# A change to a kernel

A Trainium2 kernel in raw Bass. Each change is traced through the code before it is run; then its result is given, and at the end why.

## The inputs

From the reference program:

~~~python
kernel_name = 'mk_conv_attn_hybrid_d4_conv_nhwc96_r4_de6c17'
~~~

The reference program's inputs, by name, type and shape:

~~~text
x: float32 [32, 56, 56, 24]
L0_conv_ln1_g: float32 [24]
L0_conv_ln1_b: float32 [24]
L0_conv_wq: float32 [24, 24]
L0_conv_wk: float32 [24, 24]
L0_conv_wv: float32 [24, 24]
L0_conv_wo: float32 [24, 24]
L0_conv_bo: float32 [24]
L0_conv_w1: float32 [24, 96]
L0_conv_b1: float32 [96]
L0_conv_w2: float32 [96, 24]
L0_conv_b2: float32 [24]
L0_conv_ln2_g: float32 [24]
L0_conv_ln2_b: float32 [24]
L1_conv_ln_w: float32 [24]
L1_conv_ln_b: float32 [24]
L1_conv_w_in: float32 [24, 96]
L1_conv_b_in: float32 [96]
L1_conv_conv_w: float32 [3, 3, 48, 24]
L1_conv_conv_b: float32 [24]
L2_attn_w1: float32 [48, 24]
L2_attn_bn1_gamma: float32 [48]
L2_attn_bn1_beta: float32 [48]
L2_attn_bn1_mean: float32 [48]
L2_attn_bn1_var: float32 [48]
L2_attn_r: float32 [48, 48]
L2_attn_i: float32 [48, 48]
L2_attn_rb: float32 [48]
L2_attn_ib: float32 [48]
L2_attn_w2: float32 [24, 48]
L2_attn_bn2_gamma: float32 [24]
L2_attn_bn2_beta: float32 [24]
L2_attn_bn2_mean: float32 [24]
L2_attn_bn2_var: float32 [24]
L2_ffn_W1: float32 [96, 24]
L2_ffn_b1: float32 [96]
L2_ffn_W2: float32 [24, 96]
L2_ffn_b2: float32 [24]
L3_attn_w1: float32 [48, 24]
L3_attn_bn1_gamma: float32 [48]
L3_attn_bn1_beta: float32 [48]
L3_attn_bn1_mean: float32 [48]
L3_attn_bn1_var: float32 [48]
L3_attn_r: float32 [48, 48]
L3_attn_i: float32 [48, 48]
L3_attn_rb: float32 [48]
L3_attn_ib: float32 [48]
L3_attn_w2: float32 [24, 48]
L3_attn_bn2_gamma: float32 [24]
L3_attn_bn2_beta: float32 [24]
L3_attn_bn2_mean: float32 [24]
L3_attn_bn2_var: float32 [24]
L3_ffn_W1: float32 [96, 24]
L3_ffn_b1: float32 [96]
L3_ffn_W2: float32 [24, 96]
L3_ffn_b2: float32 [24]
~~~

## The kernel

This version passes the check below. Parts that the changes do not touch are left out, as marked.

~~~python
import numpy as np
from contextlib import ExitStack
import concourse.bass as bass
from concourse import mybir
from concourse.alu_op_type import AluOpType as ALU
F32 = mybir.dt.float32
F16 = mybir.dt.float16
F8 = mybir.dt.float8e5
ACT = mybir.ActivationFunctionType
AX = mybir.AxisListType
B, HW, C = 32, 56, 24
NTOK = HW * HW
QI = 4
NQ = B // QI
RW = 32
WS, SHIFT, NH, DH = 7, 3, 3, 8
L = WS * WS
NW = HW // WS
# ... lines 19 to 21 left out
CI = 48
TR = 8
TT = TR * HW
NT = HW // TR
# ... lines 26 to 37 left out
PADW = HW + 2
KEEP = [("center", 128), ("variance", 128), ("hmask", 3), ("wo", 128),
# ... lines 40 to 49 left out
    at, out = 0, {}
# ... lines 51 to 54 left out
KEEP_AT, KEEP_N = offsets(KEEP)
RAW_AT, RAW_N = offsets(RAW)
RAW_LOADED = RAW_AT["w2"][0]
LN_WIN1, LN_WIN2, LN_CONV, LN_FIRST = 0, 1, 2, 7
def LN_MIX(l):
# ... lines 60 to 80 stand in the diff
                order.append((LN_FFN(l), s))
            if l == 0 and 0 <= s - 2 < NT:
                order.append((LN_MIX(1), s - 2))
            if l == 1 and s < NW:
                order.append((LN_WIN1, s))
    return order
LN_ORDER = _tile_order()
LN_N = len(LN_ORDER)
LN_AT = {t: k for k, t in enumerate(LN_ORDER)}
LN_AT.update({(LN_FIRST, i): i - NW for i in range(NW)})
def ln_count(q, k):
# ... lines 92 to 97 stand in the diff
    which, i = LN_ORDER[k] if k >= 0 else (LN_FIRST, k + NW)
    if which == LN_FIRST:
# ... lines 100 to 125 stand in the diff
def query_bank(u):
    return 6 if u else 5
def key_bank(u):
    return 7 if u else 4
# ... lines 130 to 166 left out
def build_kernel(nc, x, keep, raw, g2, g4, out, nq=NQ):
    ctx = ExitStack()
    with ctx:
        def sb(name, shape, dt=F32):
            return ctx.enter_context(nc.sbuf_tensor(name, shape, dt))
        def sem(name):
            return ctx.enter_context(nc.semaphore(name))
        keep_sb = sb("keep_sb", [128, KEEP_N])
        g2_sb = sb("g2_sb", [120, HALF, 3 * HW])
        turns = sb("turns", [121, 2, 2 * HW])
        terms = sb("terms", [121, 2, 2, CI])
        piece = sb("piece", [121, 2, CHUNK, 2 * HW])
        f1_all = nc.dram_tensor("f1_all", (2, 121, CI * 2 * HW), F32, kind="Internal").ap()
        spike = sb("spike", [128, 1])
        g4_sb = sb("g4_sb", [122, HW, 2, HW])
        clip = sb("clip", [112, 2])
# ... lines 183 to 191 stand in the diff
        ident = sb("ident", [128, 128])
        spread = sb("spread", [128, 128])
        w1 = sb("w1", [128, HID])
        w2 = sb("w2", [HID, RW])
        wconv = sb("wconv", [128, 9, RW])
        mix1 = sb("mix1", [128, 2, QI * CI])
        mix2 = sb("mix2", [YR, 2, 2 * RW])
        ffn1 = sb("ffn1", [128, 2, HC, 128], F8)
        ffn2 = sb("ffn2", [128, 2, HC, 128], F8)
        fb8 = sb("fb8", [128, 2 * (HC + 1)], F8)
        fb = sb("fb", [128, 2 * (HC + 1)])
        bn_bias = sb("bn_bias", [128, 2])
        area_hz = sb("area_hz", [128, 2 * NTOK + 64 * PAIR])
        area_ty = sb("area_ty", [128, HW * PAIR + NTOK + HW * 64])
# ... lines 206 to 208 left out
        ps = ctx.enter_context(nc.psum_tensor("ps", [128, 8, 512], F32))
        def K(name):
            at, n = KEEP_AT[name]
            return keep_sb[:, at:at + n]
# ... lines 213 to 215 left out
        xhc = xh[:, :].rearrange("p (w h) -> p w h", h=64)
# ... lines 217 to 224 left out
        at = 0
        km, at = part(area_h, at, 2, NW, NH * L)
        qk, at = part(area_h, NTOK, 5, NW, PADL)
        qs, ks = qk[:, 0:2], qk[:, 2:5]
        mx, at = part(area_h, at, 2, 2 * NW * NH)
        mxt, at = part(area_h, at, 2, SIDE)
        assert at <= 2 * NTOK
        qm, at = part(area_t, 0, 3, NW, NH * L)
        pt, at = part(area_t, at, 2, 2, 6 * L)
        assert at <= HW * PAIR
        osb, at = part(area_y, 0, 2, TW)
        osn, at = part(area_y, at, 2, TW)
        lns, at = part(area_y, at, TW)
        rec, at = part(area_y, at, TW)
        assert at <= NTOK
# ... lines 240 to 245 left out
        pad = area_t[:, 0:PADW * PADW].rearrange("p (h w) -> p h w", w=PADW)
        yc, at = [None, None], 0
        for g in range(GROUPS):
            yc[g], at = part(area_y, at, QI, CW[g])
        assert at <= NTOK
# ... lines 251 to 259 left out
        m29, at = part(area_t, 0, QI * CI)
        down, at = part(area_t, at, 2, 2 * RW)
        yy = area_h[:, 0:2 * NTOK].rearrange("p (g n) -> p g n", g=2)
        xq8 = area_t[:, 0:NTOK // 4].bitcast(F8)
        at = NTOK // 4
        a16 = area_t[:, at:at + HC * TT].bitcast(F16).rearrange("p (b m n) -> p b m n", b=2, m=HC)
        at += HC * TT
        r16 = area_t[:, at:at + HC * TT // 2].bitcast(F16).rearrange("p (m n) -> p m n", m=HC)
        at += HC * TT // 2
        hq8 = area_t[:, at:at + HC * TT // 2].bitcast(F8).rearrange("p (b m n) -> p b m n", b=2, m=HC)
        at += HC * TT // 2
        o16 = area_t[:, at:at + TT].bitcast(F16).rearrange("p (b n) -> p b n", b=2)
        at += TT
        p16 = area_t[:, at:at + TT // 2].bitcast(F16)
        assert at + TT // 2 <= HW * PAIR
# ... lines 275 to 277 left out
        su_pe, su_ve, su_sc = sem("setup_product"), sem("setup_vector"), sem("setup_root")
        centered, squared, var_made, logged, root, normed = (
            sem("centered"), sem("squared"), sem("variance_made"), sem("variance_logged"),
# ... lines 281 to 294 left out
        border, conved, neg_exped, log1ped, sigmoided, silued, conv_moved, conv_added = (
            sem("border_zeroed"), sem("conv_made"), sem("conv_negative_exp"), sem("conv_log"),
            sem("conv_sigmoid"), sem("silu_done"), sem("silu_at_its_image"), sem("conv_added"))
# ... lines 298 to 304 left out
            sem("mixer_kept_by_vector"))
        f_up, f_half, f_relu, f_hid, f_down, f_out, f_bias, ffn_added = (
            sem("ffn_up"), sem("ffn_up_half"), sem("ffn_relu"), sem("ffn_hidden"), sem("ffn_down"),
            sem("ffn_down_half"), sem("ffn_biased"), sem("ffn_added"))
# ... lines 309 to 314 stand in the diff
            sp.dma_start(area_h[:, 0:RAW_LOADED], raw[:, 0:RAW_LOADED]).then_inc(loaded, 16)
            sp.sem_inc(stored, 1)
            def load(q):
                sp.dma_start(xw[:, :], x[bass.ds(q, 1), :, :].rearrange("a p n -> (a p) n")
                             ).then_inc(x_loaded, 16)
            def store(q):
                for a, b in ((0, NT - 1), (NT - 1, NT)):
                    sp.wait_ge(ffn_added, q * 2 * NT + NT + b)
                    for j in range(QI):
                        sp.dma_start(out[bass.ds(q, 1), C * j:C * j + C, TT * a:TT * b].rearrange("a p n -> (a p) n"),
                                     xs[RW * j:RW * j + C, TT * a:TT * b]).then_inc(stored, 16)
# ... lines 326 to 394 left out
        def _(gp):
# ... lines 396 to 399 left out
            def ones_in_ring():
                gp.sem_inc(passed_gp, 1)
                for jj in range(2):
                    r = slice(64 * jj, 64 * jj + L)
# ... lines 404 to 407 left out
            gp.wait_ge(su_ve, N_SETUP_VE)
# ... lines 409 to 432 left out
            gp.tensor_scalar(back, back, -1.0, None, ALU.mult).then_inc(signs_made, 1)
            gp.wait_ge(signs_made, 3)
            whole = [121, CHUNK, 2 * HW]
            for n in range(2 * CI // CHUNK):
# ... lines 437 to 439 left out
                for u in range(2):
                    gp.tensor_tensor(
                        piece[:, u, :, :], terms[:, l, u, c0:c0 + CHUNK].unsqueeze(2).broadcast_to(whole),
                        turns[:, u, :].unsqueeze(1).broadcast_to(whole), ALU.mult).then_inc(table_made, 1)
# ... lines 444 to 449 left out
            def input_pads():
                gp.memset(xhc[:, 1:HW, HW:64], 0.0)
                gp.memset(xhc[:, 0, HW + 1:64], 0.0)
                gp.tensor_copy(xhc[:, 0, HW:HW + 1], spike[:, :]).then_inc(extra, 1)
            for q in range(nq):
                gp.wait_ge(attended, q * NW + NW)
                gp.sem_inc(passed_gp, 1)
                gp.memset(pad[:, 0:1, :], 0.0)
                gp.memset(pad[:, HW + 1:HW + 2, :], 0.0)
                gp.memset(pad[:, 1:HW + 1, 0:1], 0.0)
                gp.memset(pad[:, 1:HW + 1, HW + 1:HW + 2], 0.0).then_inc(border, 1)
                gp.wait_ge(stored, 1 + q * 32 * QI)
                xv = xw[:, :].rearrange("p (i w a b) -> p i a w b", w=NW, a=WS, b=WS)
                ov = xs[:, :].rearrange("p (h w) -> p h w", w=HW)
                for n_row, i in enumerate(MLP_ORDER):
                    gp.wait_ge(mlp_added, q * NW + n_row + 1)
                    gp.sem_inc(passed_gp, 1)
                    top = WS - SHIFT
                    rows = ((0, WS, WS * i + SHIFT),) if i < NW - 1 else (
                        (0, top, HW - top), (top, WS, 0))
                    cols = ((0, NW - 1, 0, WS, SHIFT), (NW - 1, NW, 0, top, HW - top),
                            (NW - 1, NW, top, WS, 0))
                    for a0, a1, h in rows:
# ... lines 473 to 492 left out
        def mixer_move(stage, j, n):
            bank = bank_of(n)
            if stage == ST_H:
                at = h1[0:121, 0:1, 4 * j:4 * j + 1]
                dst = bass.AP(at.tensor, at.offset, [*at.ap[0:1], [64, 2], [120, CI], [1, 4]])
                return dst, ps[0:121, bank, 0:4 * PAIR].rearrange("p (w a s) -> p a s w", a=2, s=CI)
            if stage == ST_F1:
                return (tt[0:120, :, :, 8 * j:8 * j + 8].rearrange("p r k (s g) -> p (r k) s g", g=2),
                        ps[0:120, bank:bank + 2, 0:TT].rearrange("p g (s n) -> p n s g", n=2 * HW))
            if stage == ST_F2:
                return (zz[j % 2][0:112, :, 0:HALF:HALF - 1].rearrange("p s k -> p k s"),
                        ps[0:112, bank, 0:2 * PAIR].rearrange("p (k s) -> p k s", k=2))
            if stage == ST_I1:
                c = 8 * (j // 2)
                return (vv[0:122, :, CI * (j % 2) + c:CI * (j % 2) + c + 8],
                        ps[0:122, bank, 0:TT].rearrange("p (s n) -> p n s", n=HW))
            return (yy[0:YR, :, :].rearrange("p g (h w) -> p (g h) w", w=HW)[:, :, 4 * j:4 * j + 4],
                    ps[0:YR, bank, 0:TT].rearrange("p (w h) -> p h w", h=2 * HW))
# ... lines 511 to 516 left out
        def _(act):
            act.wait_ge(su_ve, 1)
            act.activation(R("var"), R("var"), ACT.Sqrt).then_inc(su_sc, 1)
            def square(q, which, i):
                k = LN_AT[which, i]
                w = ln_width(which)
# ... lines 523 to 536 stand in the diff
                act.activation(rs[:, k % 2, 0:w], lv[:, k % 2, 0:w], ACT.Exp, scale=-0.5
                               ).then_inc(root, 1)
            def norm(q, which):
                for i in range(NW + 1):
                    if i < NW:
                        square(q, which, i)
                    if i >= 1:
                        invert(q, which, i - 1)
            def window_attention(q):
                for n in range(-8, STEPS + 4):
# ... lines 547 to 573 left out
                    if dw == 1 and 0 <= t - 1 < NW:
                        act.wait_ge(sum_spread, q * NW + t)
                        act.activation(lns, ps[:, 5, 0:TW], ACT.Ln).then_inc(sum_logged, 1)
# ... lines 577 to 579 left out
                        act.activation(rec, lns, ACT.Exp, scale=-1.0).then_inc(sum_inverted, 1)
                    if dw == 1 and 0 <= t + 1 < NW:
# ... lines 582 to 585 left out
                        act.activation(mxt[0:2 * NW * NH, u % 2, :], ps[0:2 * NW * NH, 6, 0:SIDE], ACT.Copy,
                                       scale=-1.0).then_inc(max_kept, 1)
                    if dw == 2 and 0 <= t - 2 < NW:
                        square(q, LN_WIN2, t - 2)
                    if dw == 3 and 0 <= t - 2 < NW:
                        invert(q, LN_WIN2, t - 2)
                square(q, LN_WIN2, NW - 1)
                invert(q, LN_WIN2, NW - 1)
# ... lines 594 to 597 left out
                        act.wait_ge(down_made, q * NW + u // 2 - 1)
                    b = 2 * (u % 3)
                    act.activation(hid[0:HID, u % 4, :, :], ps[0:HID, b:b + 2, 0:TW], ACT.Gelu
                                   ).then_inc(geglu, 1)
# ... lines 602 to 609 stand in the diff
                    k = (q * GROUPS + g) * 2
                    act.wait_ge(conved, q * GROUPS + g + 1)
                    for p in range(2):
                        act.activation(yc[g][:, 2 * p:2 * p + 2, :],
                                       ps[:, 4 * g + 2 * p:4 * g + 2 * p + 2, 0:CW[g]], ACT.Exp, scale=-1.0,
                                       bias=act_bias[:, 0:1]).then_inc(neg_exped, 1)
                    for p in range(2):
                        o = yc[g][:, 2 * p:2 * p + 2, :]
                        act.wait_ge(neg_exped, k + p + 1)
                        act.activation(o, o, ACT.Ln, bias=act_bias[:, 1:2]).then_inc(log1ped, 1)
                    for p in range(2):
                        o = yc[g][:, 2 * p:2 * p + 2, :]
# ... lines 622 to 629 stand in the diff
                for st in range(ST_FFN):
                    for j in range(ST_STEPS[st]):
                        n = step_of(l, st, j)
                        if on_scalar(n):
                            act.wait_ge(filled, q * FILLS + n + 1)
# ... lines 635 to 637 left out
            def ffn(q, l):
                for s in range(FFN_SLOTS):
                    if 0 <= s - 1 < NT:
                        invert(q, LN_FFN(l), s - 1)
                    if l == 0 and 0 <= s - 3 < NT:
                        invert(q, LN_MIX(1), s - 3)
                    if l == 1 and 0 <= s - 1 < NW:
                        invert(q, LN_WIN1, s - 1)
                    if 0 <= s - 2 < NT:
# ... lines 647 to 650 left out
                        act.activation(o16[:, s % 2, :], ps[:, 7, 0:TT], ACT.Copy
                                       ).then_inc(f_out, 1)
                    if 0 <= s - 1 < NT:
                        k = l * NT + s - 1
                        for m in range(HC):
# ... lines 656 to 658 left out
                            act.activation(a16[:, (s - 1) % 2, m, :], ps[:, 4 + m, 0:TT], ACT.Copy
# ... lines 660 to 662 left out
                    if l == 0 and 0 <= s - 2 < NT:
                        square(q, LN_MIX(1), s - 2)
# ... lines 665 to 676 left out
        def _(ve):
            n_su, n_half = [0], [0]
            def su(ins):
                n_su[0] += 1
                ins.then_inc(su_ve, 1)
                ve.wait_ge(su_ve, n_su[0])
            ve.wait_ge(loaded, 32)
            su(ve.tensor_scalar(R("var"), R("var"), EPS, None, ALU.add))
            ve.wait_ge(su_sc, 1)
            su(ve.reciprocal(R("var"), R("var")))
            su(ve.tensor_tensor(R("gamma"), R("gamma"), R("var"), ALU.mult))
            su(ve.tensor_tensor(R("mean"), R("mean"), R("gamma"), ALU.mult))
            su(ve.tensor_tensor(R("beta"), R("beta"), R("mean"), ALU.subtract))
            ve.wait_ge(down_loaded, 48)
            for l in range(2):
                a, b = l * QI * CI, (l + 1) * QI * CI
                su(ve.tensor_tensor(R("mean")[:, a:b], R("m28"), R("beta")[:, a:b], ALU.mult))
                su(ve.tensor_tensor(R("var")[:, a:b], R(f"mix1_{l}"), R("gamma")[:, a:b], ALU.mult))
                su(ve.tensor_tensor(mix1[:, l, :], R("var")[:, a:b], R("mean")[:, a:b], ALU.add))
                a = 2 * QI * CI + l * 2 * RW
                su(ve.tensor_tensor(mix2[:, l, :], down[0:YR, l, :],
                                    R("gamma")[0:YR, a:a + 2 * RW], ALU.mult))
                su(ve.tensor_copy(ffn1[:, l, :, :].rearrange("p m n -> p (m n)"), R(f"ffn1_{l}"),
                                  saturate=False))
                su(ve.tensor_copy(ffn2[:, l, :, :].rearrange("p m n -> p (m n)"), R(f"ffn2_{l}"),
                                  saturate=False))
            ve.wait_ge(m29_loaded, 32)
            for l in range(2):
                su(ve.scalar_tensor_tensor(mix1[:, l, :], m29, float(HW), mix1[:, l, :], ALU.mult, ALU.add))
            su(ve.tensor_reduce(spike[:, :], m29.rearrange("p (j n) -> p n j", j=QI)[:, 0:1, :], AX.X, ALU.add))
            su(ve.tensor_copy(bn_bias[:, :], R("beta")[:, NBN - 2:NBN]))
            su(ve.tensor_scalar(act_bias[:, 0:1], K("cb"), -1.0, None, ALU.mult))
            su(ve.tensor_scalar(act_bias[:, 1:2], K("cb"), 0.0, 1.0, ALU.mult, ALU.add))
            su(ve.tensor_copy(fb8[:, :], R("fb"), saturate=False))
            su(ve.tensor_copy(fb[:, :], fb8[:, :]))
            ve.wait_ge(su_pe, 5)
            su(ve.tensor_scalar(wq[:, :], ps[:, 0, 0:128], float(DH) ** -0.5, None, ALU.mult))
            su(ve.tensor_copy(wk[:, :], ps[:, 0, 128:256]))
            wk28 = wk[:, :].rearrange("p (j n) -> p j n", n=RW)[:, :, 28:29]
            su(ve.tensor_tensor(wk28, wk28, R("m28").rearrange("p (j n) -> p j n", n=CI)[:, :, 0:1], ALU.add))
            wv_of = ps[:, 0, 256:256 + 3 * QI * 2 * VW].rearrange("p (t g jj u n) -> p t u jj g n",
                                                          t=3, g=2, jj=2, u=2)
            for h, (ti, u) in enumerate(((0, 0), (0, 1), (1, 0))):
                su(ve.tensor_copy(wv[:, :, :].rearrange("p jj (g h d) -> p h jj g d", g=2, h=NH)[:, h],
                                  wv_of[:, ti, u, :, :, 0:DH]))
            su(ve.tensor_reduce(w1[:, :].rearrange("p (m n) -> p m n", m=HC),
                                ps[:, 1, 0:HC * 128].rearrange("p (m j n) -> p m n j", m=HC, j=QI),
                                AX.X, ALU.add))
            su(ve.tensor_copy(R("d1")[0:CI, :].rearrange("p (j n) -> p j n", n=RW),
                              ps[0:CI, 1, HC * 128:HC * 128 + RW].unsqueeze(1).broadcast_to([CI, QI, RW])))
            n_win = n_su[0]
            assert n_win == N_WIN, n_win
            ve.wait_ge(su_pe, 6)
            su(ve.tensor_copy(wconv[:, :, :], ps[:, 0, 0:9 * RW].rearrange("p (t n) -> p t n", t=9)))
            assert n_su[0] == N_SETUP_VE, n_su[0]
            def scale(q, which, i, o, **kw):
                k = LN_AT[which, i]
                w = ln_width(which)
                ve.wait_ge(root, ln_count(q, k))
                a, b = ps[:, center_bank(k), 0:w], rs[:, k % 2, 0:w]
                if len(o.shape) == 3:
                    a, b = (v.rearrange("p (h w) -> p h w", w=o.shape[2]) for v in (a, b))
# ... lines 739 to 746 stand in the diff
                scale(q, LN_MIX(l), i,
                      xhc[:, :, TR * i:TR * i + TR].rearrange("p w h -> p h w"))
            def window_attention(q):
                for n in range(-8, STEPS + 5):
# ... lines 751 to 762 left out
                    if dw == 0 and 0 <= t - 2 < NW:
                        sl = slice(TW * (t - 2), TW * (t - 1))
                        ve.wait_ge(projected, q * NW + t - 1)
                        ve.scalar_tensor_tensor(xw[:, sl], ps[:, 5, 0:TW], K("bo"), xw[:, sl],
                                                ALU.add, ALU.add).then_inc(attended, 1)
                    if dw == 0 and 0 <= t - 3 < NW:
                        scale_windows(q, LN_WIN2, t - 3)
                    if dw == 1 and t + 2 < NW:
# ... lines 771 to 774 left out
                        ve.tensor_tensor(
                            km[:, u % 2, :, :].rearrange("p w (h n) -> p w h n", n=L),
                            ks[:, u % 3, :, 0:L].unsqueeze(2).broadcast_to([128, NW, NH, L]),
                            K("hmask").unsqueeze(1).unsqueeze(3).broadcast_to([128, NW, NH, L]),
                            ALU.mult).then_inc(k_masked, 1)
# ... lines 780 to 792 left out
                    if dw == 3 and t + 2 < NW:
# ... lines 794 to 797 left out
                        ve.tensor_tensor(
                            qm[:, u % 3, :, :].rearrange("p w (h n) -> p w h n", n=L),
                            qs[:, u % 2, :, 0:L].unsqueeze(2).broadcast_to([128, NW, NH, L]),
                            K("hmask").unsqueeze(1).unsqueeze(3).broadcast_to([128, NW, NH, L]),
                            ALU.mult).then_inc(q_masked, 1)
                    if dw == 2 and 0 <= t - 1 < NW:
# ... lines 804 to 806 left out
                        ve.tensor_tensor(osn[:, (t - 1) % 2, :], osb[:, (t - 1) % 2, :], rec, ALU.mult
                                         ).then_inc(out_normed, 1)
            def mlp(q):
                for i in range(NW):
                    ve.wait_ge(down_made, q * NW + i + 1)
                    row = MLP_ORDER[i]
                    sl = slice(TW * row, TW * row + TW)
# ... lines 814 to 820 stand in the diff
                        k = (q * GROUPS + g) * 2 + p
                        o = yc[g][:, 2 * p:2 * p + 2, :]
                        ve.wait_ge(sigmoided, k + 1)
                        ve.scalar_tensor_tensor(o, ps[:, 4 * g + 2 * p:4 * g + 2 * p + 2, 0:CW[g]], K("cb"), o,
                                                ALU.add, ALU.mult).then_inc(silued, 1)
                    for c in range(CHUNKS):
                        sl = chunk_rows(g, c)
# ... lines 828 to 837 stand in the diff
                        n = step_of(l, st, j)
                        if not on_scalar(n):
                            ve.wait_ge(filled, q * FILLS + n + 1)
                            if st == ST_F2:
# ... lines 842 to 855 left out
            def ffn(q, l):
                o = l * (HC + 1)
                for s in range(FFN_SLOTS):
                    if s < NT:
                        n = step_of(l, ST_FFN, s)
                        ve.wait_ge(filled, q * FILLS + n + 1)
                        sl = slice(TT * s, TT * s + TT)
                        ve.scalar_tensor_tensor(xs[:, sl], ps[:, 7, 0:TT], bn_bias[:, l:l + 1],
                                                xs[:, sl], ALU.add, ALU.add).then_inc(ve_kept, 1)
                    if 0 <= s - 1 < NT:
                        scale(q, LN_FFN(l), s - 1, xq8[:, TT * (s - 1):TT * s], saturate=False)
                    if l == 0 and 0 <= s - 3 < NT:
                        scale_mix(q, 1, s - 3)
                    if l == 1 and 0 <= s - 1 < NW:
                        scale_windows(q, LN_WIN1, s - 1)
                    if 0 <= s - 2 < NT:
# ... lines 872 to 878 left out
                        sl = slice(TT * (s - 2), TT * (s - 1))
                        ve.tensor_tensor(xs[:, sl], xs[:, sl], p16, ALU.add).then_inc(ffn_added, 1)
                    if 0 <= s - 1 < NT:
# ... lines 882 to 888 left out
                        ve.wait_ge(f_relu, (q * 2 * NT + k + 1) * HC)
                        if k >= 2:
                            ve.wait_ge(f_down, q * 2 * NT + k - 1)
                        ve.sem_inc(passed_ve, 1)
# ... lines 893 to 898 stand in the diff
                scale_windows(q, LN_WIN2, NW - 1)
                mlp(q)
                conv(q)
                for l in range(2):
# ... lines 903 to 905 left out
        def _(pe):
            def mm(o, a, b, start=True, stop=True):
                return pe.matmul(o, a, b, start=start, stop=stop)
            def blocks(bank, w, still, moving):
                for o in range(0, 128, BLOCK):
                    r = slice(o, o + BLOCK)
                    ins = mm(ps[r, bank, 0:w], still[r, r], moving[r, :])
                return ins
            pe.wait_ge(loaded, 32)
            mm(ps[:, 0, 0:128], R("d1"), R("wq")).then_inc(su_pe, 1)
            mm(ps[:, 0, 128:256], R("d1"), R("wk")).then_inc(su_pe, 1)
            mm(ps[:, 0, 256:256 + 3 * QI * 2 * VW], R("d1"), R("wv")).then_inc(su_pe, 1)
            mm(ps[:, 1, 0:HC * 128], R("d2"), R("w1")).then_inc(su_pe, 1)
            mm(ps[0:CI, 1, HC * 128:HC * 128 + RW], R("win")[0:RW, :], R("d3")[0:RW, :]).then_inc(su_pe, 1)
            def conv_weights():
                pe.wait_ge(su_ve, N_WIN)
                mm(ps[:, 0, 0:9 * RW], R("d1")[0:CI, :], R("conv")[0:CI, :]).then_inc(su_pe, 1)
            def keep_busy(bank, n):
                for _ in range(n):
                    mm(ps[:, bank, 0:TT], K("center"), keep_sb[:, 0:TT])
            def center(q, which, i, src):
                k = LN_AT[which, i]
                w = ln_width(which)
                before = user_before(center_bank, k)
                if before is not None:
                    pe.wait_ge(normed, ln_count(q, before))
                blocks(center_bank(k), w, K("center"), src[:, w * i:w * i + w]).then_inc(centered, 1)
            def variance(q, which, i):
                k = LN_AT[which, i]
                w = ln_width(which)
                before = user_before(variance_bank, k)
                pe.wait_ge(squared, ln_count(q, k))
                if before is not None:
                    pe.wait_ge(logged, ln_count(q, before))
                blocks(variance_bank(k), w, K("variance"), sq[:, k % 2, 0:w]).then_inc(var_made, 1)
            def norm(q, which):
                for i in range(-2, NW):
                    if i == 1:
                        conv_weights()
                    if i + 2 < NW:
                        center(q, which, i + 2, xw)
# ... lines 947 to 952 stand in the diff
                blocks(key_bank(0), TW, wk, xt).then_inc(k_made, 1)
                blocks(query_bank(0), TW, wq, xt).then_inc(q_made, 1)
            def window_attention(q):
                def quadrants(bank, still, moving, w, dst):
                    for j in range(QI):
                        g, jj = j // 2, j % 2
                        r = slice(RW * j, RW * j + RW)
                        ins = mm(ps[PADL * jj:PADL * jj + PADL, bank + g, dst:dst + NH * L],
# ... lines 961 to 966 stand in the diff
                for n in range(-8, STEPS + 4):
                    t, dw = n // 4, n % 4
                    k = n + AHEAD
                    if 0 <= k < STEPS:
# ... lines 971 to 994 left out
                    if 0 <= k < STEPS:
# ... lines 996 to 1001 left out
                        for i in range(2):
                            w = 2 * (k % 4) + i
                            for h in range(NH):
                                for g in range(2):
                                    o = NH * L * i + L * h
                                    ins = mm(ps[PADL * g:PADL * g + PADL, 4, L * w:L * w + L],
# ... lines 1008 to 1010 left out
                    if dw == 0 and 1 <= t + 2 < NW:
# ... lines 1012 to 1015 left out
                        if t >= 3:
                            pe.wait_ge(logged, ln_count(q, LN_AT[LN_WIN2, t - 3]))
# ... lines 1018 to 1020 left out
                        if t >= 3:
                            pe.wait_ge(normed, ln_count(q, LN_AT[LN_WIN2, t - 3]))
# ... lines 1023 to 1028 left out
                    if dw == 1 and 0 <= t + 1 < NW:
                        u = t + 1
                        pe.wait_ge(k_kept, q * NW + min(u + 2, NW))
                        for w in range(NW):
                            for jj in range(2):
                                ins = mm(ps[PADL * jj:PADL * jj + L, 7, 2 * C * w:2 * C * w + 2 * C],
# ... lines 1035 to 1038 left out
                        mm(ps[0:2 * NW * NH, 6, 0:SIDE], mx[0:SIDE, u % 2, :], ident[0:SIDE, 0:SIDE]
                           ).then_inc(max_turned, 1)
                    if dw == 3 and 0 <= t - 1 < NW:
                        pe.wait_ge(out_normed, q * NW + t)
                        blocks(5, TW, K("wo"), osn[:, (t - 1) % 2, :]).then_inc(projected, 1)
                    if dw == 2 and 0 <= t - 2 < NW:
# ... lines 1045 to 1047 left out
                        center(q, LN_WIN2, t - 2, xw)
                    if dw == 3 and 0 <= t - 2 < NW:
                        if t + 1 < NW:
                            pe.wait_ge(v_kept, q * NW + t + 2)
                        variance(q, LN_WIN2, t - 2)
            def mlp(q):
                pe.wait_ge(w2_loaded, 16 * HC)
                for i in range(NW + 1):
                    if i < NW:
                        row = MLP_ORDER[i]
                        if i == 1:
                            pe.wait_ge(attended, q * NW + NW)
                            center(q, LN_WIN2, NW - 1, xw)
                            variance(q, LN_WIN2, NW - 1)
                        pe.wait_ge(normed, ln_count(q, LN_AT[LN_WIN2, row]))
                        for p in range(2):
# ... lines 1064 to 1067 left out
                            for jj in range(2):
                                r = slice(64 * p + RW * jj, 64 * p + RW * jj + RW)
                                ins = mm(ps[0:HID, 2 * (u % 3) + jj, 0:TW], w1[r, :],
                                         xh[r, TW * row:TW * row + TW])
                            ins.then_inc(up_made, 1)
                    if i >= 1:
                        i1 = i - 1
                        if i1 >= 2:
                            pe.wait_ge(mlp_added, q * NW + i1 - 1)
                        pe.wait_ge(geglu, q * 2 * NW + 2 * i1 + 2)
                        pe.sem_inc(passed_pe, 1)
                        for j in range(QI):
                            ins = mm(ps[RW * j:RW * j + RW, down_bank(i1), 0:TW], w2[:, :],
# ... lines 1081 to 1089 stand in the diff
                    for c in range(CHUNKS):
                        h = GROUP_AT[g] + CR[g] * c + dy
                        for j in range(QI):
                            r = slice(RW * j, RW * j + RW)
                            ins = mm(ps[RW * c:RW * c + RW, 4 * g + j, 0:CW[g]].rearrange("p (h w) -> p h w", w=HW),
                                     wconv[r, n, :], pad[r, h:h + CR[g], dx:dx + HW], start=n == 0, stop=n == 8)
                    return ins
                def move(g):
                    pe.wait_ge(silued, (q * GROUPS + g + 1) * 2)
                    pe.sem_inc(passed_pe, 1)
                    for c in range(CHUNKS):
                        r = slice(RW * c, RW * c + RW)
                        for j in range(QI):
# ... lines 1103 to 1136 stand in the diff
                for n in range(6, 9):
                    ins = tap(1, n)
# ... lines 1139 to 1153 stand in the diff
                    if k is not None:
                        if on_scalar(k):
                            pe.wait_ge(sc_kept, q * SC_FILLS + scalar_fills(k + 1))
                        else:
                            pe.wait_ge(ve_kept, q * VE_FILLS + vector_fills(k + 1))
                def all_kept(n):
                    if scalar_fills(n):
                        pe.wait_ge(sc_kept, q * SC_FILLS + scalar_fills(n))
# ... lines 1162 to 1168 stand in the diff
                    bank_free(n)
                    pe.sem_inc(passed_pe, 1)
                    for i in range(4):
                        w = 4 * j + i
                        for g in range(2):
                            r = slice(64 * g, 64 * g + 64)
                            ins = mm(ps[r, bank_of(n), PAIR * i:PAIR * i + PAIR],
                                     xhc[r, w, :], mix1[r, l, PAIR * g:PAIR * g + PAIR])
# ... lines 1177 to 1179 left out
                for j in range(ST_STEPS[ST_F1]):
# ... lines 1181 to 1183 left out
                    for i in range(4):
                        c, o = 4 * j + i, 2 * HW * i
                        for g in range(2):
                            r = slice(64 * g, 64 * g + HW + 1)
                            ins = mm(ps[0:120, bank_of(n) + g, o:o + 2 * HW], h1[r, c, :], f1s[r, c, :])
# ... lines 1189 to 1191 left out
                def spectrum(k1, bank, o, moving):
                    for r in range(2):
                        for a in range(2):
                            rows = slice(64 * a, 64 * a + HW)
                            b = tt[rows, r, k1:HW - k1 + 1:HW - 2 * k1, :] if moving == 2 else tt[rows, r, k1, :]
                            ins = mm(ps[0:112, bank + 2 * a, o:o + moving * PAIR],
                                     g2_sb[rows, k1, HW - HW * r:3 * HW - HW * r], b, start=r == 0, stop=r == 1)
# ... lines 1199 to 1219 left out
                for j in range(ST_STEPS[ST_I1]):
# ... lines 1221 to 1223 left out
                    for i in range(8):
                        c, o = 8 * (j // 2) + i, HW * i
                        mm(ps[0:64, bank_of(n), o:o + HW], zcols(j % 2, c, 64), f3[0:112, 0, :])
                        ins = mm(ps[64:122, bank_of(n), o:o + HW], zcols(j % 2, c, 2 * HALF), f3[0:112, 1, :])
                    ins.then_inc(filled, 1)
                all_kept(step_of(l, ST_I2))
                for j in range(ST_STEPS[ST_I2]):
# ... lines 1231 to 1233 left out
                    for i in range(4):
                        n2, o = 4 * j + i, 2 * HW * i
                        b = g4_sb[:, n2, :, :].rearrange("p g h -> p (g h)")
                        mm(ps[0:64, bank_of(n), o:o + 2 * HW], vv[0:122, n2, 0:64], b)
                        ins = mm(ps[64:YR, bank_of(n), o:o + 2 * HW], vv[0:122, n2, CI:PAIR], b)
                    ins.then_inc(filled, 1)
                all_kept(step_of(l, ST_FFN))
            def ffn(q, l):
                for s in range(FFN_SLOTS):
                    if s < NT:
# ... lines 1244 to 1247 left out
                        for g in range(2):
                            for a in range(2):
                                o = 64 * g + RW * a
                                ins = mm(ps[o:o + RW, 7, 0:TT], mix2[:, l, RW * a:RW * a + RW],
                                         yy[0:YR, g, TT * s:TT * s + TT])
                        ins.then_inc(filled, 1)
                    if l == 1 and s == NT + 1 and q + 1 < nq:
                        pe.wait_ge(normed, ln_count(q, LN_AT[LN_WIN1, 0]))
                        pe.wait_ge(f_half, (q + 1) * 2 * NT * HC)
                        first_keys(q + 1)
                    if 0 <= s - 1 < NT:
                        variance(q, LN_FFN(l), s - 1)
                    if l == 0 and 0 <= s - 3 < NT:
                        variance(q, LN_MIX(1), s - 3)
                    if l == 1 and 0 <= s - 1 < NW:
                        variance(q, LN_WIN1, s - 1)
                    if 0 <= s - 2 < NT:
# ... lines 1265 to 1272 left out
                        for m in range(HC):
                            ins = mm(ps[:, 7, 0:TT], ffn2[:, l, m, :], hq8[:, i % 2, m, :],
                                     start=m == 0, stop=m == HC - 1)
                        ins.then_inc(f_down, 1)
                    if 0 <= s - 1 < NT:
                        i = s - 1
                        k = q * 2 * NT + l * NT + i
                        if i == 0:
                            keep_busy(4, 2)
                        pe.wait_ge(normed, ln_count(q, LN_AT[LN_FFN(l), i]))
                        for m in range(HC):
# ... lines 1284 to 1286 left out
                            mm(ps[:, 4 + m, 0:TT], ffn1[:, l, m, :], xq8[:, TT * i:TT * i + TT]
                               ).then_inc(f_up, 1)
                    if s < NT:
                        pe.wait_ge(ve_kept, q * VE_FILLS + vector_fills(step_of(l, ST_FFN, s) + 1))
                        center(q, LN_FFN(l), s, xs)
                    if l == 0 and s > NT:
                        keep_busy(4, 1)
                    if l == 0 and 0 <= s - 2 < NT:
                        pe.wait_ge(ffn_added, q * 2 * NT + s - 1)
                        center(q, LN_MIX(1), s - 2, xs)
                    if l == 1 and s < NW:
                        if s == 0:
                            pe.wait_ge(x_loaded, q * 16 + 32)
                        center(q, LN_WIN1, s, xw)
            pe.wait_ge(x_loaded, 16)
            norm(0, LN_FIRST)
            pe.wait_ge(normed, NW)
# ... lines 1304 to 1312 left out
    at, n = offsets(table)
# ... lines 1314 to 1318 left out
def _blocks(a, rows, cols, cw):
    o = np.zeros((QI, RW, a.shape[1], QI, cw), np.float32)
    for j in range(QI):
        o[j, :rows, :, j, :cols] = a[:rows, :, :cols]
# ... lines 1323 to 1333 left out
def _constants():
# ... lines 1335 to 1337 left out
    c["center"] = np.kron(np.eye(QI), m)
# ... lines 1339 to 1342 left out
    c["variance"] = np.kron(np.eye(QI), m)
# ... lines 1344 to 1370 left out
def kernel(**inputs):
# ... lines 1372 to 1376 left out
    x = np.roll(a["x"], (-SHIFT, -SHIFT), (1, 2)).reshape(NQ, QI, NW, WS, NW, WS, C)
    xa = np.zeros((NQ, QI, RW, NW, NW, WS, WS), np.float32)
    xa[:, :, :C] = x.transpose(0, 1, 6, 2, 4, 3, 5)
    region = np.zeros((NW, WS), int)
    region[-1, WS - SHIFT:] = 1
# ... lines 1382 to 1452 left out
~~~

## The check

Each version is built for the chip and then run in the instruction-level simulator with its race detector on. The run must end, and the outputs must be finite and agree with the reference within bounds. A version can fail by a data race, a semaphore race, a deadlock, NaN or inf, wrong values, a read of memory that it has not written, or a refusal by the build. The simulator fills memory that was never written with NaN and refuses most reads of bytes that still belong to an earlier tile. The race detector takes semaphore waits and drains, with what follows from them, as order. Queue order serves between TensorE's matmuls and transposes, except in the row-tile case below; on another engine it does not order a compute instruction's write after an earlier compute instruction's read, whatever the distance. It also counts as data races, when nothing orders them, two engines on one PSUM bank and 32-partition quadrant, reads included; two matmuls from different row tiles of one tiling mode into one bank and quadrant; and two Pool instructions in which different Q7 cores both read or both write the same 16 partitions, the cores being counted from each operand's start partition. A wait on an engine's compute instruction covers its earlier compute instructions. Most reads of SBUF or PSUM bytes last written under another tensor's name are refused, padding included.

## Change 1, to the kernel above

~~~diff
--- before.py
+++ after.py
@@ -60,21 +60,21 @@
     return 3 + 2 * l
 def LN_FFN(l):
     return 4 + 2 * l
-GROUPS, GROUP_AT = 2, [0, 4 * TR]
+GROUPS, GROUP_AT = 2, [0, HW // 2]
 CHUNKS = 4
-CR = [TR, (HW - 4 * TR) // CHUNKS]
+CR = [HW // 2 // CHUNKS] * 2
 CW = [n * HW for n in CR]
 def chunk_rows(g, c):
     at = GROUP_AT[g] + CR[g] * c
     return slice(HW * at, HW * (at + CR[g]))
-def chunks_under(i):
-    if i < CHUNKS:
-        return i + 1
-    return CHUNKS + (TR * i + TR - 1 - GROUP_AT[1]) // CR[1] + 1
 FFN_SLOTS = NT + 3
+NP = 4
+PR = HW // NP
+PT = PR * HW
+PH = PT // 2
 def _tile_order():
-    order = [(LN_WIN2, i) for i in range(NW)] + [(LN_CONV, 0), (LN_CONV, 1)]
-    order += [(LN_CONV, i) for i in range(2, NT)] + [(LN_MIX(0), i) for i in range(NT)]
+    order = [(LN_WIN2, i) for i in range(NW)]
+    order += [(LN_CONV, i) for i in range(NP)] + [(LN_MIX(0), i) for i in range(NP)]
     for l in range(2):
         for s in range(FFN_SLOTS):
             if s < NT:
@@ -92,6 +92,8 @@
     return q * LN_N + NW + k + 1
 def ln_width(which):
     return TW if which in (LN_FIRST, LN_WIN1, LN_WIN2) else TT
+def in_pairs(which):
+    return which in (LN_CONV, LN_MIX(0))
 def two_before(k):
     return k >= 2 or -NW + 2 <= k < 0
 def center_bank(k):
@@ -100,26 +102,23 @@
         return 4 + i % 4
     if which == LN_WIN2:
         return 6
-    if which == LN_CONV:
-        return 4 + i % 3
-    if which == LN_MIX(0):
-        return i % 3
+    assert not in_pairs(which)
     return {LN_MIX(1): 1, LN_WIN1: 1}.get(which, 0)
 def variance_bank(k):
     which, i = LN_ORDER[k] if k >= 0 else (LN_FIRST, k + NW)
     if which == LN_FIRST:
         return 2 + i % 2
-    if which == LN_MIX(0):
-        return 3 if i < CHUNKS else i + 1
-    if which in (LN_WIN2, LN_CONV):
+    assert not in_pairs(which)
+    if which == LN_WIN2:
         return 7
     return {LN_MIX(1): 3, LN_WIN1: 3}.get(which, 2)
 def user_before(bank, k):
-    same = [j for j in range(0 if k >= 0 else -NW, k) if bank(j) == bank(k)]
+    same = [j for j in range(0 if k >= 0 else -NW, k)
+            if not (j >= 0 and in_pairs(LN_ORDER[j][0])) and bank(j) == bank(k)]
     return same[-1] if same else None
 MLP_ORDER = [0, NW - 1] + list(range(1, NW - 1))
 def rows_needed(i):
-    rows = {(h - SHIFT) % HW // WS for h in range(TR * i, TR * i + TR)}
+    rows = {(h - SHIFT) % HW // WS for h in range(PR * i, PR * i + PR)}
     return max(MLP_ORDER.index(w) for w in rows) + 1
 def score_bank(k):
     return 2 if k < AHEAD and k % 2 else 0
@@ -183,9 +182,9 @@
         xw = sb("xw", [128, NTOK])
         xs = sb("xs", [128, NTOK])
         act_bias = sb("act_bias", [128, 2])
-        sq = sb("sq", [128, 2, TT])
-        lv = sb("lv", [128, 2, TT])
-        rs = sb("rs", [128, 2, TT])
+        sq = sb("sq", [128, 2, PT])
+        lv = sb("lv", [128, 2, PT])
+        rs = sb("rs", [128, 2, PT])
         wq = sb("wq", [128, 128])
         wk = sb("wk", [128, 128])
         wv = sb("wv", [128, 2, 2 * C])
@@ -309,6 +308,10 @@
         passed_pe, passed_ve, passed_gp = sem("pe_passed"), sem("vector_passed"), sem("gpsimd_passed")
         N_WIN, N_SETUP_VE = 33, 34
         block = ctx.enter_context(nc.Block())
+        def pair_banks(i):
+            return ps[:, 2 * i:2 * i + 2, 0:PH]
+        def halves(v):
+            return v.rearrange("p (c n) -> p c n", n=PH)
         @block.sync
         def _(sp):
             sp.dma_start(keep_sb[:, :], keep).then_inc(loaded, 16)
@@ -523,14 +526,21 @@
                 act.wait_ge(centered, ln_count(q, k))
                 if two_before(k):
                     act.wait_ge(var_made, ln_count(q, k - 2))
+                if in_pairs(which):
+                    act.activation(halves(sq[:, k % 2, :]), pair_banks(i), ACT.Square).then_inc(squared, 1)
+                    return
                 act.activation(sq[:, k % 2, 0:w], ps[:, center_bank(k), 0:w], ACT.Square
                                ).then_inc(squared, 1)
             def invert(q, which, i):
                 k = LN_AT[which, i]
                 w = ln_width(which)
                 act.wait_ge(var_made, ln_count(q, k))
-                act.activation(lv[:, k % 2, 0:w], ps[:, variance_bank(k), 0:w], ACT.Ln
-                               ).then_inc(logged, 1)
+                if in_pairs(which):
+                    w = PT
+                    act.activation(halves(lv[:, k % 2, :]), pair_banks(i), ACT.Ln).then_inc(logged, 1)
+                else:
+                    act.activation(lv[:, k % 2, 0:w], ps[:, variance_bank(k), 0:w], ACT.Ln
+                                   ).then_inc(logged, 1)
                 if two_before(k):
                     act.wait_ge(normed, ln_count(q, k - 2))
                 act.wait_ge(logged, ln_count(q, k))
@@ -602,8 +612,8 @@
             def conv(q):
                 act.preload_act_table_set("natural_log_exp_and_others")
                 square(q, LN_CONV, 0)
-                for i in range(NT):
-                    if i + 1 < NT:
+                for i in range(NP):
+                    if i + 1 < NP:
                         square(q, LN_CONV, i + 1)
                     invert(q, LN_CONV, i)
                 for g in range(GROUPS):
@@ -622,8 +632,8 @@
                         act.wait_ge(log1ped, k + p + 1)
                         act.activation(o, o, ACT.Exp, scale=-1.0).then_inc(sigmoided, 1)
                 square(q, LN_MIX(0), 0)
-                for i in range(NT):
-                    if i + 1 < NT:
+                for i in range(NP):
+                    if i + 1 < NP:
                         square(q, LN_MIX(0), i + 1)
                     invert(q, LN_MIX(0), i)
             def mixer(q, l):
@@ -739,8 +749,17 @@
                 if kw:
                     ve.sem_inc(passed_ve, 1)
                 ve.tensor_tensor(o, a, b, ALU.mult, **kw).then_inc(normed, 1)
+            def scale_pair(q, which, i, o):
+                k = LN_AT[which, i]
+                ve.wait_ge(root, ln_count(q, k))
+                a, b = (v.rearrange("p (h w) -> p h w", w=HW)
+                        for v in (xs[:, PT * i:PT * i + PT], rs[:, k % 2, :]))
+                ve.tensor_tensor(o, a, b, ALU.mult).then_inc(normed, 1)
             def scale_conv(q, i):
-                scale(q, LN_CONV, i, pad[:, 1 + TR * i:1 + TR * i + TR, 1:1 + HW])
+                scale_pair(q, LN_CONV, i, pad[:, 1 + PR * i:1 + PR * (i + 1), 1:1 + HW])
+            def scale_first(q, i):
+                scale_pair(q, LN_MIX(0), i,
+                           xhc[:, :, PR * i:PR * (i + 1)].rearrange("p w h -> p h w"))
             def scale_windows(q, which, i):
                 scale(q, which, i, xh[:, TW * i:TW * i + TW])
             def scale_mix(q, l, i):
@@ -814,7 +833,7 @@
                     ve.scalar_tensor_tensor(xw[:, sl], ps[:, down_bank(i), 0:TW], K("b2"), xw[:, sl],
                                             ALU.add, ALU.add).then_inc(mlp_added, 1)
             def conv(q):
-                for i in range(NT):
+                for i in range(NP):
                     scale_conv(q, i)
                 for g in range(GROUPS):
                     for p in range(2):
@@ -828,10 +847,8 @@
                         ve.wait_ge(conv_moved, (q * GROUPS + g) * CHUNKS + c + 1)
                         ve.tensor_tensor(xs[:, sl], xs[:, sl], ps[:, 4 * g + c, 0:CW[g]], ALU.add
                                          ).then_inc(conv_added, 1)
-                        if g == 1 and c == 1:
-                            scale_mix(q, 0, 0)
-                for i in range(1, NT):
-                    scale_mix(q, 0, i)
+                for i in range(NP):
+                    scale_first(q, i)
             def mixer(q, l):
                 for st in range(ST_FFN):
                     for j in range(ST_STEPS[st]):
@@ -893,6 +910,9 @@
                         ve.tensor_copy(hq8[:, b, :, :], r16, saturate=False).then_inc(f_hid, 1)
             for i in range(NW):
                 scale_windows(0, LN_FIRST, i)
+            ve.wait_ge(su_pe, 8)
+            su(ve.tensor_copy(wconv[:, :, :], ps[:, 0, 0:9 * RW].rearrange("p (t n) -> p t n", t=9)))
+            su(ve.tensor_copy(mix1[:, :, :], ps[:, 1, 0:2 * QI * CI].rearrange("p (l n) -> p l n", l=2)))
             ve.wait_ge(signs_made, 2)
             for q in range(nq):
                 window_attention(q)
@@ -947,6 +967,8 @@
                     if i >= 0:
                         variance(q, which, i)
                 pe.wait_ge(su_ve, N_SETUP_VE)
+                mm(ps[:, 0, 0:9 * RW], K("center"), wconv.rearrange("p t n -> p (t n)")).then_inc(su_pe, 1)
+                mm(ps[:, 1, 0:2 * QI * CI], K("center"), mix1.rearrange("p l n -> p (l n)")).then_inc(su_pe, 1)
                 pe.wait_ge(pads_ready, 3)
             def first_keys(q):
                 xt = xh[:, 0:TW]
@@ -961,6 +983,8 @@
                                  still[r, w, :], moving[r, w, :])
                     return ins
                 pe.wait_ge(normed, q * LN_N + NW)
+                if q == 0:
+                    pe.wait_ge(su_ve, N_SETUP_VE + 2)
                 pe.wait_ge(ring_ready, 2 * q + 2)
                 if q >= 1:
                     pe.wait_ge(f_out, q * 2 * NT)
@@ -1081,9 +1105,25 @@
                                      hid[0:HID, (2 * i1 + j // 2) % 4, j % 2, :])
                         ins.then_inc(down_made, 1)
             def conv(q):
+                def center_pair(which, i):
+                    for p in range(2):
+                        r = slice(64 * p, 64 * p + 64)
+                        for c in range(2):
+                            at = PT * i + PH * c
+                            ins = mm(ps[64 * c:64 * c + 64, 2 * i + p, 0:PH], K("center")[r, r], xs[r, at:at + PH])
+                    ins.then_inc(centered, 1)
+                def variance_pair(which, i):
+                    k = LN_AT[which, i]
+                    pe.wait_ge(squared, ln_count(q, k))
+                    for c in range(2):
+                        r = slice(64 * c, 64 * c + 64)
+                        for p in range(2):
+                            ins = mm(ps[64 * p:64 * p + 64, 2 * i + c, 0:PH], K("variance")[r, r],
+                                     sq[r, k % 2, PH * p:PH * p + PH])
+                    ins.then_inc(var_made, 1)
                 def center_conv(i):
                     pe.wait_ge(reordered, q * NW + rows_needed(i))
-                    center(q, LN_CONV, i, xs)
+                    center_pair(LN_CONV, i)
                 def tap(g, n):
                     dy, dx = n // 3, n % 3
                     pe.sem_inc(passed_pe, 1)
@@ -1103,34 +1143,28 @@
                             ins = mm(ps[RW * j:RW * j + RW, 4 * g + c, 0:CW[g]], ident[r, r], yc[g][r, j, :])
                         ins.then_inc(conv_moved, 1)
                 def center_mix(i):
-                    pe.wait_ge(conv_added, q * GROUPS * CHUNKS + chunks_under(i))
-                    center(q, LN_MIX(0), i, xs)
-                def variance_mix(i):
-                    pe.wait_ge(conv_added, q * GROUPS * CHUNKS + max(CHUNKS, variance_bank(LN_AT[LN_MIX(0), i]) + 1))
-                    variance(q, LN_MIX(0), i)
+                    pe.wait_ge(conv_added, q * GROUPS * CHUNKS + max(CHUNKS, 2 * i + 2))
+                    center_pair(LN_MIX(0), i)
                 center_conv(0)
                 center_conv(1)
+                variance_pair(LN_CONV, 0)
+                center_conv(2)
+                variance_pair(LN_CONV, 1)
                 pe.wait_ge(mlp_added, q * NW + NW)
-                center_conv(2)
-                variance(q, LN_CONV, 0)
-                for i in range(3, 6):
-                    variance(q, LN_CONV, i - 2)
-                    center_conv(i)
-                variance(q, LN_CONV, 4)
+                center_conv(3)
                 pe.wait_ge(border, q + 1)
-                pe.wait_ge(normed, ln_count(q, LN_AT[LN_CONV, 3]))
+                pe.wait_ge(normed, ln_count(q, LN_AT[LN_CONV, 1]))
                 tap(0, 0)
-                center_conv(6)
+                variance_pair(LN_CONV, 2)
                 tap(0, 1)
-                variance(q, LN_CONV, 5)
                 tap(0, 2)
-                variance(q, LN_CONV, 6)
+                variance_pair(LN_CONV, 3)
                 for n in range(3, 9):
                     if n == 6:
-                        pe.wait_ge(normed, ln_count(q, LN_AT[LN_CONV, 4]))
+                        pe.wait_ge(normed, ln_count(q, LN_AT[LN_CONV, 2]))
                     ins = tap(0, n)
                 ins.then_inc(conved, 1)
-                pe.wait_ge(normed, ln_count(q, LN_AT[LN_CONV, NT - 1]))
+                pe.wait_ge(normed, ln_count(q, LN_AT[LN_CONV, 3]))
                 for n in range(6):
                     tap(1, n)
                 move(0)
@@ -1139,15 +1173,13 @@
                 ins.then_inc(conved, 1)
                 center_mix(0)
                 center_mix(1)
+                variance_pair(LN_MIX(0), 0)
+                move(1)
+                variance_pair(LN_MIX(0), 1)
                 center_mix(2)
-                pe.wait_ge(conv_added, q * GROUPS * CHUNKS + CHUNKS)
-                keep_busy(3, 2)
-                variance_mix(0)
-                move(1)
-                for i in range(1, NT):
-                    variance_mix(i)
-                    if i + 2 < NT:
-                        center_mix(i + 2)
+                center_mix(3)
+                variance_pair(LN_MIX(0), 2)
+                variance_pair(LN_MIX(0), 3)
             def mixer(q, l):
                 def bank_free(n):
                     k = step_before(n)
@@ -1162,7 +1194,7 @@
                     pe.wait_ge(ve_kept, q * VE_FILLS + vector_fills(n))
                 f3 = K("f3").rearrange("p (r n) -> p r n", r=2)
                 keep_busy(5, 2)
-                pe.wait_ge(normed, ln_count(q, LN_AT[LN_MIX(l), NT - 1]))
+                pe.wait_ge(normed, ln_count(q, LN_AT[LN_MIX(l), NT - 1 if l else NP - 1]))
                 pe.wait_ge(extra, q * 2 + l + 1)
                 for j in range(ST_STEPS[ST_H]):
                     n = step_of(l, ST_H, j)
~~~

### Trace

1. The diff, in order.
 - Tables: both conv groups become 28 rows, with CR 7 and CW 392. New NP=4, PR=14, PT=784, PH=392. LN_CONV and LN_MIX(0) become 4 tiles each in `LN_ORDER`.
 - `in_pairs`, `center_bank`, `variance_bank`, `user_before`, `rows_needed`: paired tiles leave the bank tables.
 - `sq`, `lv`, `rs` widen to 2×784.
 - `pair_banks(i)` is banks 2i and 2i+1; `halves` splits 784 columns in two.
 - ScalarE `square`/`invert` gain a paired branch, and the conv loops run NP.
 - VectorE: `scale_pair` multiplies `xs`, not the centred PSUM, by `rs`. `scale_first` writes `xhc`.
 - Setup: VectorE rewrites `wconv` and `mix1` from PSUM after `su_pe` 8. TensorE adds two matmuls into banks 0 and 1, and waits for `su_ve` 36 at q=0.
 - TensorE `conv`: `center_pair`, `variance_pair`, a new order of calls, and `keep_busy(3, 2)` removed. `mixer` waits on the new last tile.

2. Layout of a pair. `center_pair` writes `ps[64 * c:64 * c + 64, 2 * i + p, 0:PH]` from `xs` rows 64p. So bank 2i takes only row tile 0 and bank 2i+1 only row tile 64. `variance_pair` writes `ps[64 * p:..., 2 * i + c]` from `sq` rows 64c, columns PH·p, so again bank 2i+c takes row tile c. Each bank keeps one row tile. The second transposition puts image half c of partitions 64p back at partitions 64p, column block c, which is how `xs[:, PT*i:PT*i+PT]` lies. The diagonal blocks of a `kron(eye(QI), m)` are equal. 392 fp32 columns fit a bank.

3. Uncentred data: does dropping the subtraction change the result? The new matmuls form center.T @ `wconv` and center.T @ `mix1`, which moves the centring into the weights. `mix1[:, 1]` is centred as well, while LN_MIX(1) still centres its data; a mean projection applied twice is the same projection. Rows 28 and 29 of a block also go through `center`, and the lines that make `m` (1335 to 1337) are left out, so how those rows fare stays unsettled.

4. Setup order. `su_pe` reaches 6 at `conv_weights`, then 7 and 8. VectorE waits for 8 and makes `su_ve` 35 and 36. TensorE's two reads of the weights precede 8, so VectorE's rewrites follow them. `pe.wait_ge(su_ve, N_SETUP_VE + 2)` asks for 36 before any conv. Banks 0 and 1 had their readers done by `su_ve` 34, and LN_FIRST uses 2 to 7. Closed.

5. MLP to conv. `hid` products use banks 0 to 5; the last one, u=15, uses 0 and 1. Before the last down product TensorE waits for `geglu` q·16+16, so all Gelu reads are over when `center_conv(0)` writes 0,1. `rows_needed` gives 3, 5, 7, 8 for the four tiles. `center_conv(3)`, banks 6,7, stands behind `mlp_added` q·8+8. Closed.

6. LN_CONV chain. ScalarE order: sq0, sq1, inv0, sq2, inv1, sq3, inv2, inv3. TensorE: c0, c1, v0, c2, v1, c3, then `normed` of tile 1. That needs inv1, which stands behind sq2, and c2 is already issued: no cycle. `tap(0, 0)` overwrites banks 0 to 3 after that `normed`, which follows Ln 0 and Ln 1. Taps 6 to 8 need image row 28, in tile 2, and wait for it. Group 1 takes banks 4 to 7 after `normed` of tile 3. `lv` slots: the wait for `logged` k-1 covers Exp k-2. Closed.

7. `xs` on VectorE: `conv_added` writes what `scale_conv` read earlier on the same queue. The write waits for `conv_moved`, and TensorE passed `normed` of (LN_CONV, 3) before `move(0)`. Ordered.

8. LN_MIX(0) entry. `center_mix(i)` waits for max(4, 2i+2) chunks: 4, 4, 6, 8. Chunks 4 to 7 sit in banks 4 to 7, so banks 4,5 are written after chunks 4,5 were added, and 6,7 after 8. The tile's rows are chunks 2i and 2i+1. The v0, move(1), v1, c2, c3, v2, v3 order has no cycle with ScalarE's sq/inv order.

9. LN_MIX(0) exit. After `variance_pair(LN_MIX(0), 3)` TensorE enters `mixer`, whose printed lines are `keep_busy(5, 2)` and only then `pe.wait_ge(normed, ln_count(q, LN_AT[LN_MIX(l), NT - 1 if l else NP - 1]))`. `keep_busy` writes `ps[:, 5, 0:TT]` on all partitions, with no wait. Who still uses bank 5? Tile 2's pair is banks 4 and 5: `variance_pair(…, 2)` fills them and ScalarE's `act.activation(halves(lv[...]), pair_banks(i), ACT.Ln)` with i=2 reads them.

10. Is that Ln finished before `keep_busy`? TensorE's last wait is `squared` for tile 3, inside `variance_pair(…, 3)`. ScalarE's loop at i=2 issues `square(3)` first and `invert(2)` second, so squared 3 covers Ln 1 and not Ln 2. `conv_added` 8 says nothing of ScalarE's Ln 2. The earlier version had bank 5 for tile 4 of 7 and waited for squared 6, which follows inv4; its seven tiles supplied the order that four do not. The call lines 1304 to 1312 are left out and unchanged; no printed line adds a wait.

11. Consequence: TensorE writes bank 5 while ScalarE may read it, on the same quadrants. The Trainium skill's PSUM page says the hardware does not arbitrate two engines on one bank and quadrant, and colliding reads return wrong data. A late Ln would also take in the filler products instead of the variance.

12. The new SBUF is 3·2·336·4 = 8064 bytes per partition; the total cannot be formed. Later users of banks 0 to 3 stand behind the `normed` wait in `mixer`.

13. Weighing: the pair layout, weights and conv chain hold as far as printed. The unguarded `keep_busy(5, 2)` against Ln of LN_MIX(0) tile 2 has no ordering on any schedule and occurs at q=0. Wrong values would be its follow-on. The forecast is a data race on PSUM bank 5.

Verdict before the run: it fails with a data race (chance of passing: 6 in 100).

### Result

The version failed with a data race.

~~~text
PsumBankConflict: PSUM bank conflict (core 0): PE WRITE(ps) and the earlier Activation READ(ps) both use PSUM bank 5, partitions 0-31, and nothing orders them: the earlier instruction is Activation instruction #178 and engine PE is only synchronized with Activation instructions through #177.
Prior Instruction I-1856 : ACT Activation wait:S[variance_made]>=23 out=[dt.float32@lv_set:[[1568, 128], [1, 784]]] in=[dt.float32@ps_set+2048:[[4096, 128], [512, 2], [1, 392]], 0, 1, 0] func=ActivationFunctionType.Ln  update:S[variance_logged]++1
Current Instruction I-17095 :  PE Matmult out=[dt.float32@ps_set+2560:[[4096, 128], [1, 448]]] in=[dt.float32@keep_sb_set:[[502, 128], [1, 448]], dt.float32@keep_sb_set:[[502, 128], [1, 128]]] start_tensor_calc=True stop_tensor_calc=True tile_size=(128, 128) tile_position=(0, 0) 
~~~

## Trying a fix

Steps 9 and 10 found this: PE I-17095 is `keep_busy(5, 2)`, and Activation #178 is tile 2's Ln, whose input begins at byte 2048 of `ps`, bank 4. The filler needs a bank with finished readers; at l=0 bank 3 qualifies, since squared 3 covers Ln 1.

~~~diff
--- before.py
+++ after.py
@@ -1194,5 +1194,5 @@
                     pe.wait_ge(ve_kept, q * VE_FILLS + vector_fills(n))
                 f3 = K("f3").rearrange("p (r n) -> p r n", r=2)
-                keep_busy(5, 2)
+                keep_busy(5 if l else 3, 2)
                 pe.wait_ge(normed, ln_count(q, LN_AT[LN_MIX(l), NT - 1 if l else NP - 1]))
                 pe.wait_ge(extra, q * 2 + l + 1)
~~~

Bank 3 belongs to tile 1. Its Square and Ln precede `square(3)`, whose count TensorE awaited, and VectorE's chunk 3 read precedes `center_mix(1)`. Layer 1 keeps bank 5. No wait or space is added. The remaining risk is a hidden fault: the left-out `m` decides whether rows 28 and 29 of `mix1` survive the product with `center`, and the run stopped before the values were compared. The race itself should be gone. Chance of passing: 77 in 100.

The patched version passed the check.

The pass confirms that the race is gone and that nothing hidden shows; no chip ran the patched version. It cures the fault: at l=0 the filler writes a bank whose readers are done, no wait is added, and the filler keeps its place before the `normed` wait. The try's "begins at byte 2048" is false: in `ps_set+2048:[[4096, 128]` offsets count fp32 elements, so it is byte 8192, which is bank 4.

## Why change 1 failed

The rule that decides is in the check's text and in the Trainium skill's PSUM page: two engines may not use one bank and 32-partition quadrant at once, even for reads. That page says such a pair raises `PSUM_COLLISION` and corrupts reads, so an overlap would harm a chip too (not run). Before the change, bank 5's last reader in this stage was tile 4's Ln, and TensorE's wait for tile 6's Square, which comes later in ScalarE's order, covered it.

The trace in hindsight. Steps 9 and 10 decided it, and they hold: the filler writes its bank before the `normed` wait, and TensorE's last order from ScalarE stops one instruction short of the Ln.

The rows 28 and 29 that step 3 left open, resting on the omitted lines that make `m`, are settled for the simulator: the patched version keeps the weight centring and passes. The space total that step 12 could not form fits, since this version was built and run. Step 10's omitted call lines held no saving wait. The wrong values that step 13 called a follow-on were not shown; the run stopped at the conflict.

To carry over. When tiles are regrouped onto other PSUM banks, check each matmul that writes a bank without a wait of its own, a filler included: name each other engine's last access to that bank and quadrant, and check that a wait that TensorE has already passed covers that instruction, directly, through a later compute instruction of the same engine, or through another engine that had itself waited for it.
